# A change to a kernel

A Trainium2 kernel in raw Bass. Each change is traced through the code before it is run; then its result is given, and at the end why.

## The inputs

From the reference program:

~~~python
kernel_name = 'mk_decoder_postln_d2_seqx_r2_0e640f'
~~~

The reference program's inputs, by name, type and shape:

~~~text
x: float32 [8, 100, 512]
ctx_1024: float32 [8, 722, 512]
L0_attn_Wq: float32 [512, 512]
L0_attn_bq: float32 [512]
L0_attn_Wk: float32 [512, 512]
L0_attn_bk: float32 [512]
L0_attn_Wv: float32 [512, 512]
L0_attn_bv: float32 [512]
L0_attn_Wo: float32 [512, 512]
L0_attn_bo: float32 [512]
L0_xattn_WQ: float32 [512, 512]
L0_xattn_WK: float32 [512, 512]
L0_xattn_WV: float32 [512, 512]
L0_ffn_gate_w: float32 [512, 8]
L0_ffn_gate_b: float32 [8]
L0_ffn_w1: float32 [8, 512, 512]
L0_ffn_b1: float32 [8, 512]
L0_ffn_w2: float32 [8, 512, 512]
L0_ffn_b2: float32 [8, 512]
L0_ffn_w3: float32 [8, 512, 512]
L0_ffn_b3: float32 [8, 512]
L1_attn_Wq: float32 [512, 512]
L1_attn_Wk: float32 [512, 512]
L1_attn_Wv: float32 [512, 512]
L1_attn_Wo: float32 [512, 512]
L1_attn_W_down_kv: float32 [512, 128]
L1_attn_W_up_k: float32 [128, 512]
L1_attn_W_up_v: float32 [128, 512]
L1_xattn_Wq: float32 [1024, 512]
L1_xattn_bq: float32 [1024]
L1_xattn_Wk: float32 [1024, 512]
L1_xattn_bk: float32 [1024]
L1_xattn_Wv: float32 [1024, 512]
L1_xattn_bv: float32 [1024]
L1_xattn_Wo: float32 [512, 1024]
L1_xattn_bo: float32 [512]
L1_ffn_kernel: bfloat16 [512, 512]
L1_ffn_input_scale: float32 [1]
L1_ffn_kernel_scale: float32 [1]
L1_ffn_bias: bfloat16 [512]
~~~

## The kernel

This version passes the check below. Parts that the changes do not touch are left out, as marked.

~~~python
from contextlib import ExitStack
import numpy as np
import concourse.bass as bass
from concourse import mybir
ALU = mybir.AluOpType
ACT = mybir.ActivationFunctionType
AX = mybir.AxisListType
F32 = mybir.dt.float32
FR = mybir.dt.float32r
BF16 = mybir.dt.bfloat16
I32 = mybir.dt.int32
U32 = mybir.dt.uint32
P = 128
B, T, D = 8, 100, 512
S = 722
NH, HD = 16, 32
C = D // P
HPC = P // HD
N = B * T
HALF = N // 2
# ... lines 21 to 24 left out
E = 8
# ... lines 26 to 29 left out
XW = D + E
REGION = 896
MT = 20
SPARE = E * REGION
TOP = 229344
OWN = 8
ROWS = {"L0_attn_bq": 0, "L0_attn_bk": 1, "L0_attn_bv": 2, "L1_xattn_bq": 3, "L1_xattn_bk": 5,
        "L1_xattn_bv": 7, "L0_ffn_b1": 9, "L0_ffn_b2": 17, "L0_ffn_b3": 25}
NROWS = 33
# ... lines 39 to 70 left out
        self.hi, self.lo = hi, lo
# ... lines 72 to 77 left out
        last = pe.matmul(out, a, b, start=(n == 0), stop=(n == len(products) - 1))
    return last
def program(nc, g, out):
    ctx = ExitStack()
    with ctx:
        def sb(name, shape, dt=F32, where=ctx):
            return where.enter_context(nc.sbuf_tensor(name, shape, dt))
        def pair(name, shape, where=ctx):
            return Pair(sb(name + "_hi", shape, FR, where), sb(name + "_lo", shape, FR, where))
# ... lines 87 to 89 left out
        def sem(name):
            held.append(nc.alloc_semaphore(name=name))
            return held[-1]
# ... lines 93 to 96 left out
        ps = ctx.enter_context(nc.psum_tensor("ps", [P, 8, 512], F32))
        ident = sb("ident", [P, P])
        identR = sb("identR", [P, P], FR)
        BT = sb("bias_turned", [P, C, NROWS])
# ... lines 101 to 155 left out
        def tile_job(products, dst, rows=P, cols=HALF, bias=None, scale=1.0):
            return (lambda pe, bank: emit_products(pe, bank, products),
                    lambda bank: bank[0:rows, 0:cols], dst, bias, scale)
        def flip_job(blocks, dst, rows=P, cols=512, bias=None):
# ... lines 160 to 165 left out
        def turn_weight(w, dst, nrow=C, ncol=C):
# ... lines 167 to 173 left out
        def project(wT, src, dst, bias=None, scale=1.0, kc=C, mc=C):
# ... lines 175 to 203 left out
        def fold_stage(name, chunks, a_rows, b_rows, dst, b_pair=None, extras=(), extra_jobs=()):
            where = ExitStack()
            RAW = 3
# ... lines 207 to 291 left out
            made, added, stat, aggr = (sem(f"{name}_{s}") for s in ("made", "added", "stat", "aggr"))
# ... lines 293 to 401 left out
        natural = lambda w, r=C: w.rearrange("(r p) i -> p r i", p=P)
# ... lines 403 to 411 left out
        ph = ExitStack()
# ... lines 413 to 428 left out
        for key, at in ROWS.items():
# ... lines 430 to 477 left out
        def value_jobs(srcT, w, dst, kc=C):
# ... lines 479 to 507 left out
        def attention_stage(name, q, k, v, yT, masked, decay, phase, rows_landed=None, plus=None, sync=None, share_at=None):
# ... lines 509 to 538 left out
            with nc.Block() as block:
# ... lines 540 to 559 left out
                    def turn(b, rs):
                        for r in rs:
                            key = ("w", b, r)
                            pe.wait_ge(ex, unit(b, r))
                            ring_free(pe, key)
                            for c in range(C):
                                mm = nc.tensor.transpose(bank(key)[0:T, c * T:(c + 1) * T],
                                                         E_[:, b % 2, r, c, :], ident[0:T, 0:T])
                            mm.then_inc(tp, 1)
# ... lines 569 to 667 left out
                def _(act):
# ... lines 669 to 680 left out
                    def keep(key):
                        kind, b, r = key
                        act.wait_ge(tp, at[key] + 1)
                        rows_ = T if kind == "w" else P
                        if kind == "w" and b >= 2 and r == 0:
                            act.wait_ge(summed, b - 1)
                        if kind == "s" and b >= 2:
                            act.wait_ge(yn, b - 1)
                        to = aT[:, b % 2, r, :, :] if kind == "w" else share[:, b % 2, :, :]
                        nc.scalar.activation(to, bank(key)[0:rows_, :].rearrange("p (c t) -> p c t", c=C),
                                             ACT.Identity).then_inc(kept, 1)
# ... lines 692 to 713 left out
        def rope_stage():
            made, biased, swapped, t1s, t2s, added = (sem("rope_" + s) for s in (
# ... lines 716 to 721 left out
            table = lambda t: t[:, :].unsqueeze(1).to_broadcast([P, HALF // T, T])
            by_batch = lambda a: a.rearrange("p (b t) -> p b t", t=T)
            with nc.Block() as block:
# ... lines 725 to 743 left out
                def _(act):
                    for n, (w, m, h, q) in enumerate(jobs):
# ... lines 746 to 748 left out
                        nc.scalar.activation(f[:, n % 4, :], ps[:, n % 4, 0:HALF], ACT.Identity,
                                             bias=brow("L0_attn_bq" if q else "L0_attn_bk")(m)).then_inc(biased, 1)
# ... lines 751 to 762 left out
                def _(dve):
                    nc.vector.tensor_copy(causal[:], causal_f.unsqueeze(1).to_broadcast([T, C, T])).then_inc(masked, 1)
                    for n, (w, m, h, q) in enumerate(jobs):
# ... lines 766 to 772 left out
                        to = (qf if q else kf)[:, m, h * HALF:(h + 1) * HALF]
# ... lines 774 to 777 left out
        RAWS = 5
# ... lines 779 to 781 left out
        ctx_landed = [[nc.alloc_semaphore(name=f"ctx{l}_landed{i}") for i in range(RAWS)] for l in range(2)]
        def load_context(sp, layer, b):
            whole = (KT - 1) * P
            landed = ctx_landed[layer][b % RAWS]
# ... lines 786 to 826 left out
        RING = 3
# ... lines 828 to 830 left out
        def context_rows(name, qT, aT_out, scale, phase):
# ... lines 832 to 836 left out
            landed = ctx_landed[0]
# ... lines 838 to 842 left out
            def tile_kept(eng, b, j):
# ... lines 844 to 847 left out
            with nc.Block() as block:
# ... lines 849 to 855 left out
                def _(pe):
                    def turn(b, js):
                        for j in js if b < B else ():
                            n = KT * b + j
                            if j == 0:
                                pe.wait_ge(landed[b % RAWS], 32 * (b // RAWS + 1))
                            if n >= RING:
                                tile_kept(pe, (n - RING) // KT, (n - RING) % KT)
                            for c in range(C):
                                mm = nc.tensor.transpose(ps[:, n % RING, c * P:c * P + keys(j)],
                                                         raw[b % RAWS][0:keys(j), j, c * P:(c + 1) * P],
                                                         ident[0:keys(j), 0:keys(j)])
                            mm.then_inc(turned, 1)
# ... lines 869 to 886 left out
                    def value(b, c):
# ... lines 888 to 891 left out
                        for j in range(KT):
                            mm = nc.tensor.matmul(ps[:, VB, c * T:(c + 1) * T],
                                                  raw[b % RAWS][0:keys(j), j, c * P:(c + 1) * P],
                                                  pT[0:keys(j), b % 2, j, :], start=j == 0, stop=j == KT - 1,
                                                  skip_group_check=True)
# ... lines 897 to 915 left out
                def _(act):
# ... lines 917 to 925 left out
                    def expo(b):
# ... lines 927 to 930 left out
                        nc.scalar.activation(pn[:, b % 2, :], scores_of(), ACT.Exp, bias=st[:, b % 2, 1:2], scale=scale,
                                             accum_out=st[:, b % 2, 2:3]).then_inc(ex, 1)
# ... lines 933 to 991 left out
        def context_columns(name, qT, aT_out, scale, phase, rowsum, qbk, rows_landed, beside):
# ... lines 993 to 998 left out
            landed = ctx_landed[1]
# ... lines 1000 to 1005 left out
            def tile_kept(eng, b, j):
# ... lines 1007 to 1009 left out
            with nc.Block() as block:
# ... lines 1011 to 1017 left out
                def _(pe):
                    def turn(b, js):
                        for j in js if b < B else ():
                            n = KT * b + j
                            if j == 0:
                                pe.wait_ge(landed[b % RAWS], 32 * (b // RAWS + 1))
                            if n >= RING:
                                tile_kept(pe, (n - RING) // KT, (n - RING) % KT)
                            for c in range(C):
                                mm = nc.tensor.transpose(ps[:, n % RING, c * P:c * P + keys(j)],
                                                         raw[b % RAWS][0:keys(j), j, c * P:(c + 1) * P],
                                                         ident[0:keys(j), 0:keys(j)])
                            mm.then_inc(turned, 1)
# ... lines 1031 to 1041 left out
                    def value(b, c):
# ... lines 1043 to 1046 left out
                        for j in range(KT):
                            mm = nc.tensor.matmul(ps[:, VB, c * T:(c + 1) * T],
                                                  raw[b % RAWS][0:keys(j), j, c * P:(c + 1) * P],
                                                  pT[0:keys(j), b % 2, j, :], start=j == 0, stop=j == KT - 1,
                                                  skip_group_check=True)
# ... lines 1052 to 1073 left out
                def _(act):
                    def keep(b, js):
                        for j in js if b < B else ():
                            if j in BY_DVE:
                                continue
                            act.wait_ge(turned, KT * b + j + 1)
                            if b >= 2 and j == 0:
                                act.wait_ge(scored, 2 * (b - 1))
                            nc.scalar.activation(ct[b % 2][:, :, j * P:j * P + keys(j)], tile_of(b, j),
                                                 ACT.Identity).then_inc(ct_act, 1)
                    def expo(b):
                        act.wait_ge(less, b + 1)
                        for j in range(KT):
                            ins = nc.scalar.activation(pk[:, b % 2, j, :], pk[:, b % 2, j, :], ACT.Exp,
                                                       bias=st[:, b % 2, 1, j:j + 1], scale=scale)
                        ins.then_inc(ex, 1)
                    def keep_a(b):
                        act.wait_ge(used, b + 1)
                        nc.scalar.activation(aT_out[:, :, b * T:(b + 1) * T],
                                             ps[:, VB, 0:C * T].rearrange("p (c t) -> p c t", c=C),
                                             ACT.Identity).then_inc(a_kept, 1)
# ... lines 1095 to 1107 left out
                def _(dve):
                    def keep(b, js):
                        for j in js if b < B else ():
                            if j not in BY_DVE:
                                continue
                            dve.wait_ge(turned, KT * b + j + 1)
                            if b >= 2 and j == BY_DVE[0]:
                                dve.wait_ge(scored, 2 * (b - 1))
                            nc.vector.tensor_copy(ct[b % 2][:, :, j * P:j * P + keys(j)], tile_of(b, j)
                                                  ).then_inc(ct_dve, 1)
                    def shift(b):
                        for i, rows_, j0, j1 in PARTS:
# ... lines 1120 to 1122 left out
                            nc.vector.tensor_tensor(
# ... lines 1124 to 1126 left out
                                ALU.add).then_inc(shifted, 1)
                        dve.wait_ge(shifted, 2 * (b + 1))
                        nc.vector.tensor_reduce(st[:, b % 2, 0, :], pk[:, b % 2], AX.X, ALU.max).then_inc(peak, 1)
                        dve.wait_ge(peak, b + 1)
                        nc.vector.tensor_scalar(st[:, b % 2, 1, :], st[:, b % 2, 0, :], -scale, None,
                                                ALU.mult).then_inc(less, 1)
                    def share(b):
# ... lines 1134 to 1136 left out
                        nc.vector.tensor_reduce(st[:, b % 2, 0, :], pk[:, b % 2], AX.X, ALU.add).then_inc(sums, 1)
# ... lines 1138 to 1140 left out
                        nc.vector.tensor_tensor(pT[:, b % 2], pk[:, b % 2],
                                                st[:, b % 2, 2, :].unsqueeze(2).to_broadcast([P, KT, T]),
                                                ALU.mult).then_inc(even, 1)
                    def count(b):
                        dve.wait_ge(summed, b + 1)
                        nc.vector.tensor_copy(rowsum[:, b:b + 1], ps[0:T, 5, 0:1]).then_inc(counted, 1)
# ... lines 1147 to 1174 left out
        rk, rv = (sb_at("l1_raw_" + n, [P, C, D], turned_at + 4 * C * D * i) for i, n in enumerate("kv"))
        rq_at = TOP - 4 * C * D
        rq = sb_at("l1_raw_q", [P, C, D], rq_at)
        rd, ru = (sb_at("l1_raw_" + n, [P, C, P], rq_at - 4 * C * P * (i + 1)) for i, n in enumerate(("down", "up_k")))
        rw = bo_rows[:].rearrange("p (c d) -> p c d", c=C)
        pq = Pair(*(sb_at("l1_pq_" + half, [P, C, D], shelf_at + 4 * C * D * i, FR) for i, half in enumerate(("hi", "lo"))))
        pu, pw = (Pair(*(sb_at(f"l1_{n}_{half}", [P, 1, D], turned_at + 4 * D * (C + 2 * i + j), FR)
                         for j, half in enumerate(("hi", "lo")))) for i, n in enumerate(("pu", "pw")))
        chunked = lambda t: Pair(*(h[:, 0, :].rearrange("l (c d) -> l c d", c=C) for h in (t.hi, t.lo)))
        picks_at = rq_at - 4 * 2 * C * P - 4 * C * (HD + P)
        prep_at = picks_at - 4 * C * (D + 2 * LAT)
        sT = sb_at("l1_sT", [P, C, D], prep_at)
        wd = Pair(*(sb_at("l1_wd_" + half, [P, C, LAT], prep_at + 4 * C * (D + LAT * i), FR) for i, half in enumerate(("hi", "lo"))))
# ... lines 1188 to 1210 stand in the diff
        wq1 = sb_at("x1_wq", [P, HC, D], second_at)
        wk1 = (sb_at("x1_wk0", [P, C, D], second_at + 4 * HC * D), sb_at("x1_wk1", [P, C, D], xT_at + 4 * HC * D))
        woT = sb_at("x1_woT", [P, HC, D], turned_at)
        rows3 = sb_at("x1_rows", [3 * HD, D], shelf_at)
        in_wo1, in_wv1, in_wq1, in_wk1, in_decay, in_kv, in_qup = (nc.alloc_semaphore(name="x1_" + n) for n in (
            "in_wo", "in_wv", "in_wq", "in_wk", "in_decay", "in_kv", "in_qup"))
        PER = C * N // XW
        rows_own = sb_at("rows_own", [P, OWN, XW], shelf_at)
        def rows_of_tile(i):
            if i < OWN:
                return rows_own[:, i, :]
            half = xT.hi if i < OWN + PER else xT.lo
# ... lines 1223 to 1229 stand in the diff
        route = sb("route", [P, 4 * E * E + 2 * E + MT * (2 * E + 1)], F32, gt)
        early32, early = sb("earlier32", [T, T], F32, gt), sb("earlier", [T, T], BF16, gt)
        ones = sb("ones", [T, P], BF16, gt)
        lg = sb("logits", [E, B, T], F32, gt)
        gs = sb("gate_stat", [E, 3, B], F32, gt)
# ... lines 1235 to 1240 left out
        ind = sb("chosen", [T, B, E], F32, gt)
        indh = sb("chosen_half", [T, B, E], BF16, gt)
        spot = sb("spot", [T, B, E], F32, gt)
        spot2 = sb("spot2", [T, B, E], F32, gt)
        place = sb("place", [T, 2, B], F32, gt)
# ... lines 1246 to 1252 stand in the diff
                       ("expert", E), ("row", MT)):
            tables[key] = route[:, at0:at0 + n]
            at0 += n
        chain, mm_s, lg_s = sem("gate_chain"), sem("gate_mm"), sem("gate_act")
        routed = (nc.alloc_semaphore(name="in_route"), 32)
        assert nc.sbuf_base <= TOP - 4 * HC * D
        def fold_loads(sp):
            sp.dma_start(wo1[:], natural(g["L1_xattn_Wo"])).then_inc(in_wo1, 16)
# ... lines 1261 to 1264 left out
            for i in range(2):
                sp.dma_start(wk1[i][:], natural(g["L1_xattn_Wk"][i * C * P:(i + 1) * C * P, :])).then_inc(in_wk1, 16)
# ... lines 1267 to 1269 left out
        col = lambda key, k: BT[:, k % C, ROWS[key] + k // C:ROWS[key] + k // C + 1]
        folded, fold_kept = sem("folded"), sem("fold_kept")
        FOLD = ([("turn", c) for c in range(HC)] + [("n1", m) for m in range(C)] + [("rows", 0), ("m1", 0), ("cols", 0), ("bvo", 0)]
                + [("m1", m) for m in range(1, C)])
        fold_at = {u: n for n, u in enumerate(FOLD)}
# ... lines 1275 to 1281 stand in the diff
            @block.vector
            def _(dve):
                done = [0]
                def step(ins):
                    ins.then_inc(chain, 1)
                    done[0] += 1
                    dve.wait_ge(chain, done[0])
# ... lines 1289 to 1327 left out
                by = lambda t, n: t.rearrange("p (i e) -> p i e", e=n)
                dve.wait_ge(mm_s, 5)
                step(nc.vector.tensor_copy(count[:, 0, :], ps[:, 4, 0:E]))
                NS = REGION // P
                step(nc.vector.tensor_tensor(by(grid[:, 0:E * NS], NS),
# ... lines 1333 to 1351 stand in the diff
                step(nc.vector.tensor_reduce(tf[:, 2, :], tmp, AX.X, ALU.max))
                step(nc.vector.tensor_tensor(mine[:], across(tables["expert"], MT), down(tf[:, 2, :], MT), ALU.is_equal))
                step(nc.vector.scalar_tensor_tensor(tf[:, 3, :], tf[:, 2, :], float(REGION), tables["row"],
                                                    ALU.mult, ALU.add))
# ... lines 1356 to 1384 stand in the diff
                    mm = emit_products(nc.tensor, ps[0:E, h, 0:HALF],
                                       [(gw[:, k, :], xf[:, k, h * HALF:(h + 1) * HALF]) for k in range(C)])
                    mm.then_inc(mm_s, 1)
                def fold(*kinds):
                    for n in (fold_at[u] for u in kinds):
                        fold_one(n)
                def fold_one(n):
# ... lines 1392 to 1417 left out
                    elif kind == "cols":
                        pe.wait_ge(fold_kept, fold_at["rows", 0] + 1)
                        for i in range(2):
                            for c in range(C):
                                nc.tensor.matmul(bank[:, i * C + c:i * C + c + 1], rows3[:, c * P:(c + 1) * P],
                                                 ident[0:3 * HD, i * HD:i * HD + 1], start=True, stop=True,
                                                 skip_group_check=True)
# ... lines 1425 to 1454 left out
            def _(act):
                for h in range(2):
                    act.wait_ge(mm_s, h + 1)
                    nc.scalar.activation(lg[:, 4 * h:4 * h + 4, :].rearrange("e b t -> e (b t)"), ps[0:E, h, 0:HALF],
                                         ACT.Identity, bias=gb[:]).then_inc(lg_s, 1)
                act.wait_ge(chain, CH["sub"])
                nc.scalar.activation(lg[:], lg[:], ACT.Exp).then_inc(lg_s, 1)
                for n, (kind, m) in enumerate(FOLD):
                    act.wait_ge(folded, n + 1)
                    bank = fold_bank(n)
                    if kind == "rows":
                        to, src = rows3[:, :], bank[0:3 * HD, :]
                    elif kind == "cols":
                        nc.scalar.activation(aux[:], bank[:, 0:C], ACT.Identity)
                        nc.scalar.activation(uz[:], bank[:, C:2 * C], ACT.Identity)
                        to, src = bb[:], bank[:, 2 * C:2 * C + 1]
                    elif kind == "bvo":
                        to, src = bvo[:], bank
                    else:
                        to, src = {"turn": woT, "n1": n1, "m1": m1}[kind][:, m, :], bank
                    nc.scalar.activation(to, src, ACT.Identity).then_inc(fold_kept, 1)
# ... lines 1476 to 1484 stand in the diff
                    gather(sp, i)
            @block.gpsimd
            def _(pool):
                pool.wait_ge(cleared, 16)
                pool.wait_ge(chain, CH["placed"])
                for b in range(B):
                    for c in range(2):
                        nc.gpsimd.indirect_dma_start(
                            rows_dram, bass.IndirectOffsetOnAxis(places[:, c, b:b + 1], 0), xa[0:T, b, :], None
# ... lines 1494 to 1618 stand in the diff
                    elif 0 <= n - PREP_AT - 2 < len(PREP):
                        at = n - PREP_AT - 2
                        dve.wait_ge(prep_hi, at + 1)
# ... lines 1622 to 1634 stand in the diff
        in_picks, in_ro = nc.alloc_semaphore(name="in_picks"), (nc.alloc_semaphore(name="in_ro"), 16)
        def attention_loads(sp):
            sp.dma_start(picks[:], g["picks"]).then_inc(in_picks, 16)
            sp.dma_start(spreads[:], g["spreads"]).then_inc(in_picks, 16)
            sp.dma_start(ro[:], natural(g["L1_attn_Wo"])).then_inc(in_ro[0], 16)
# ... lines 1640 to 1646 stand in the diff
        ph.close()
        free_semaphores()
        PIECE = C * D // B
        k_tmp = [sb(f"k_quant{i}", [P, PIECE], F32, late) for i in range(2)]
# ... lines 1651 to 1654 left out
        ph = ExitStack()
# ... lines 1656 to 1670 left out
        def late_loads(sp):
            context_ahead(1, 2)(sp)
            sp.dma_start(bo_rows[:], g["L1_xattn_bo"].partition_broadcast(P)).then_inc(in_bo1, 16)
            sp.dma_start(kq[:].rearrange("p (c d) -> p c d", c=C), natural(g["L1_ffn_kernel"])).then_inc(in_f8[0], 16)
# ... lines 1675 to 1686 left out
        halves, ones = sem("m1_halves"), sem("ones1")
        def split_high(act):
            nc.scalar.activation(m1p.hi[:, :, :], m1[:], ACT.Identity).then_inc(halves, 1)
            nc.scalar.activation(uzp.hi[:, :, :], whole_u, ACT.Identity).then_inc(halves, 1)
        def split_low(dve):
            dve.wait_ge(halves, 1)
            nc.vector.tensor_tensor(m1p.lo[:, :, :], m1[:], m1p.hi[:, :, :].bitcast(F32), ALU.subtract).then_inc(halves, 1)
            dve.wait_ge(halves, 3)
            nc.vector.tensor_tensor(uzp.lo[:, :, :], whole_u, uzp.hi[:, :, :].bitcast(F32), ALU.subtract).then_inc(halves, 1)
# ... lines 1696 to 1698 left out
            nc.vector.tensor_tensor(sc_in[:, 2:3], sc_in[:, 0:1], sc_k[:, 0:1], ALU.mult).then_inc(ones, 1)
# ... lines 1700 to 1703 left out
        ph = ExitStack()
# ... lines 1705 to 1712 left out
        k_step = sem("kernel_step")
# ... lines 1714 to 1740 left out
        rounded, scaled_in, step_s, tps, cps, mms, evs, bss, wide, ident_s = (sem("f8_" + s) for s in (
# ... lines 1742 to 1746 left out
        with nc.Block() as block:
            @block.scalar
            def _(act):
                def scale_in(b):
                    nc.scalar.activation(x16[:, b, :], x[0:T, b, :], ACT.Identity).then_inc(rounded, 1)
# ... lines 1752 to 1756 left out
                for b in range(B):
                    act.wait_ge(tps, b + 1)
                    bank = ps[:, b % 2, :].bitcast(BF16)
                    nc.scalar.activation(xqT[:, :, b * T:(b + 1) * T],
                                         bank[:, 0:C * T].rearrange("p (c t) -> p c t", c=C),
                                         ACT.Identity).then_inc(cps, 1)
# ... lines 1763 to 1768 left out
            def _(dve):
                def finish(b):
                    dve.wait_ge(evs, b + 1)
                    nc.vector.tensor_tensor(y16[:, b, :], y16[:, b, :], bias16[0:T, :], ALU.add).then_inc(bss, 1)
# ... lines 1773 to 1849 left out
~~~

## The check

Each version is built for the chip and then run in the instruction-level simulator with its race detector on. The run must end, and the outputs must be finite and agree with the reference within bounds. A version can fail by a data race, a semaphore race, a deadlock, NaN or inf, wrong values, a read of memory that it has not written, or a refusal by the build. The simulator fills memory that was never written with NaN and refuses most reads of bytes that still belong to an earlier tile.

## Change 1, to the kernel above

~~~diff
--- before.py
+++ after.py
@@ -1188,23 +1188,23 @@
         ro = sb_at("l1_ro", [P, C, D], rq_at)
         ph = ExitStack()
         indT = sb("indT", [E, N], FR, ph)
-        Vn = pair("v_natural", [E, D], ph)
+        chosen_tile = sb("chosen_tile", [MT, N], FR, ph)
+        Vn = pair("v_natural", [MT, D], ph)
         ff = ExitStack()
         NL = 3
         w_at = nc.sbuf_base
-        w = sb("ffn_w", [P, 2, NL, C, D], F32, ff)
-        bias = sb("ffn_bias", [P, 2, NL, D], F32, ff)
+        SLOTS = 6
+        w = sb("ffn_w", [P, SLOTS, C, D], F32, ff)
         expert_w = [g[f"L0_ffn_w{i}"].rearrange("e (c p) o -> p e c o", p=P) for i in (1, 2, 3)]
-        expert_b = [g[f"L0_ffn_b{i}"] for i in (1, 2, 3)]
-        w_landed = [sem(f"ffn_landed{l}") for l in range(NL)]
-        WHOLE = 2 * 16
-        def load_layer(r, l, expert):
-            if r:
-                nc.sync.wait_ge(w_landed[l], WHOLE * r)
-            nc.sync.dma_start(w[:, r % 2, l, :, :], expert_w[l][:, bass.ds(expert, 1)].rearrange("p a c o -> p (a c) o")
-                              ).then_inc(w_landed[l], 16)
-            nc.sync.dma_start(bias[:, r % 2, l, :], expert_b[l][bass.ds(expert, 1), :].to_broadcast([P, D])
-                              ).then_inc(w_landed[l], 16)
+        units = [(t - l, l) for t in range(MT + NL - 1) for l in range(NL) if 0 <= t - l < MT]
+        unit_at = {u: n for n, u in enumerate(units)}
+        w_landed = [sem(f"ffn_landed{s}") for s in range(SLOTS)]
+        def expert_of(sp, i):
+            return sp.value_load(table[0:1, 0, i:i + 1], min_val=0, max_val=E - 1)
+        def load_unit(sp, n, expert):
+            i, l = units[n]
+            sp.dma_start(w[:, n % SLOTS, :, :], expert_w[l][:, bass.ds(expert, 1)].rearrange("p a c o -> p (a c) o")
+                         ).then_inc(w_landed[n % SLOTS], 16)
         second_at = w_at + 4 * NL * C * D
         wo1 = sb_at("x1_wo", [P, C, 2 * D], xT_at)
         wv1 = sb_at("x1_wv", [P, HC, D], TOP - 4 * HC * D)
@@ -1223,7 +1223,9 @@
             at = (i - OWN) % PER * XW
             return half[:, :, :].rearrange("p c n -> p (c n)")[:, at:at + XW].bitcast(F32)
         places = sb("places", [T, 2, B], U32, ff)
-        table = sb("tile_table", [P, 5, MT], I32, ff)
+        table = sb("tile_table", [P, 2, MT], I32, ff)
+        bsel = sb("tile_bias", [P, C, MT, NL], F32, ff)
+        mineT = sb("tile_expert_turned", [E, MT], FR, ff)
         mine = sb("tile_expert", [P, MT, E], F32, ff)
         scattered = sem("rows_scattered")
         gt = ExitStack()
@@ -1246,7 +1248,9 @@
         count = sb("count", [P, 5, E], F32, gt)
         grid = sb("grid", [P, MT * E], F32, gt)
         grid2 = sb("grid2", [P, MT * E], F32, gt)
-        tf = sb("tile_f", [P, 6, MT], F32, gt)
+        tf = sb("tile_f", [P, 4, MT], F32, gt)
+        picked = sb("picked_bias", [P, MT, NL, E], F32, gt)
+        turning = sb("turning", [E, MT, E], F32, gt)
         tables = {}
         at0 = 0
         for key, n in (("base", E), ("steps", E * (REGION // P)), ("before", E * E), ("tile", MT * E),
@@ -1275,7 +1279,7 @@
         fold_bank = lambda n: ps[:, (7, 0, 1)[n % 3], :]
         gathered = [sem(f"rows_gathered{i}") for i in range(MT)]
         def gather(sp, i):
-            row = sp.value_load(table[0:1, 2, i:i + 1], min_val=0, max_val=SPARE)
+            row = sp.value_load(table[0:1, 1, i:i + 1], min_val=0, max_val=SPARE)
             sp.dma_start(rows_of_tile(i), rows_dram[bass.ds(row, P), :]).then_inc(gathered[i], 16)
         with nc.Block() as block:
             CH = {}
@@ -1333,19 +1337,16 @@
                                              count[:, 0, :].unsqueeze(2).to_broadcast([P, E, NS]),
                                              by(tables["steps"], NS), ALU.is_gt))
                 step(nc.vector.tensor_reduce(count[:, 1, :], by(grid[:, 0:E * NS], NS), AX.X, ALU.add))
-                tiles_of, begin, full, rank = (count[:, n, :] for n in range(1, 5))
+                tiles_of, begin, full = (count[:, n, :] for n in range(1, 4))
                 square = by(grid[:, 0:E * E], E)
                 across = lambda t, n=E: t.unsqueeze(1).to_broadcast([P, n, E])
                 down = lambda t, n: t.unsqueeze(2).to_broadcast([P, n, E])
                 step(nc.vector.tensor_scalar(full, tiles_of, 1.0, None, ALU.min))
                 step(nc.vector.tensor_tensor(square, by(tables["before"], E), across(tiles_of), ALU.mult))
                 step(nc.vector.tensor_reduce(begin, square, AX.X, ALU.add))
-                step(nc.vector.tensor_tensor(square, by(tables["before"], E), across(full), ALU.mult))
-                step(nc.vector.tensor_reduce(rank, square, AX.X, ALU.add))
                 opened, tmp = by(grid[:, :], E), by(grid2[:, :], E)
                 step(nc.vector.tensor_tensor(opened, across(begin, MT), by(tables["tile"], E), ALU.is_le))
                 step(nc.vector.tensor_tensor(opened, opened, across(full, MT), ALU.mult))
-                step(nc.vector.tensor_reduce(tf[:, 0, :], opened, AX.X, ALU.add))
                 step(nc.vector.tensor_tensor(tmp, opened, across(begin, MT), ALU.mult))
                 step(nc.vector.tensor_reduce(tf[:, 1, :], tmp, AX.X, ALU.max))
                 step(nc.vector.tensor_tensor(tmp, opened, across(tables["expert"], MT), ALU.mult))
@@ -1356,29 +1357,21 @@
                 step(nc.vector.scalar_tensor_tensor(tf[:, 3, :], tf[:, 1, :], float(-P), tf[:, 3, :],
                                                     ALU.mult, ALU.add))
                 step(nc.vector.tensor_scalar(tf[:, 3, :], tf[:, 3, :], float(SPARE), None, ALU.min))
-                same = by(grid2[:, 0:E * E], E)
-                step(nc.vector.tensor_tensor(same, across(rank), down(tables["expert"], E), ALU.is_equal))
-                step(nc.vector.tensor_tensor(same, same, across(full), ALU.mult))
-                step(nc.vector.tensor_tensor(square, same, across(tables["expert"]), ALU.mult))
-                step(nc.vector.tensor_reduce(tf[:, 4, 0:E], square, AX.X, ALU.add))
-                step(nc.vector.tensor_tensor(same, across(rank), down(tables["expert"], E), ALU.is_le))
-                step(nc.vector.tensor_tensor(same, same, across(tiles_of), ALU.mult))
-                step(nc.vector.tensor_reduce(tf[:, 5, 0:E], same, AX.X, ALU.add))
-                step(nc.vector.tensor_tensor(full, tables["expert"],
-                                             tf[:, 0, MT - 1:MT].to_broadcast([P, E]), ALU.subtract))
-                step(nc.vector.tensor_scalar(full, full, -1.0, float(MT), ALU.is_ge, ALU.mult))
-                step(nc.vector.tensor_tensor(tf[:, 5, 0:E], tf[:, 5, 0:E], full, ALU.add))
-                step(nc.vector.tensor_scalar(tf[:, 5, 0:E], tf[:, 5, 0:E], float(MT), None, ALU.min))
-                nc.vector.tensor_scalar(table[:, 0, :], tf[:, 0, :], float(WHOLE), None, ALU.mult)
-                nc.vector.tensor_copy(table[:, 2:3, :], tf[:, 3:4, :])
-                nc.vector.tensor_copy(table[:, 3:5, 0:E], tf[:, 4:6, 0:E])
-                step(nc.vector.tensor_scalar(tf[:, 1, :], tf[:, 0, :], 1.0, None, ALU.subtract))
-                step(nc.vector.tensor_copy(table[:, 1:2, :], tf[:, 1:2, :]))
-                step(nc.vector.tensor_scalar(table[:, 1, :], table[:, 1, :], 1, None, ALU.bitwise_and))
+                nc.vector.tensor_copy(table[:, 0:1, :], tf[:, 2:3, :])
+                step(nc.vector.tensor_copy(table[:, 1:2, :], tf[:, 3:4, :]))
                 CH["table"] = done[0]
                 dve.wait_ge(mm_s, 6)
                 for h in range(2):
                     step(nc.vector.tensor_copy(indT[:, h * HALF:(h + 1) * HALF], ps[0:E, 5 + h, 0:HALF]))
+                first_bias = ROWS["L0_ffn_b1"]
+                for c in range(C):
+                    of_expert = BT[:, c, first_bias:first_bias + NL * E].rearrange("p (l e) -> p l e", e=E)
+                    step(nc.vector.tensor_tensor(picked[:], mine[:].unsqueeze(2).to_broadcast([P, MT, NL, E]),
+                                                 of_expert.unsqueeze(1).to_broadcast([P, MT, NL, E]), ALU.mult))
+                    step(nc.vector.tensor_reduce(bsel[:, c], picked[:], AX.X, ALU.add))
+                step(nc.vector.tensor_tensor(turning[:], mine[0:E], ident[0:E, 0:E].unsqueeze(1).to_broadcast([E, MT, E]),
+                                             ALU.mult))
+                step(nc.vector.tensor_reduce(mineT[:], turning[:], AX.X, ALU.max))
             @block.tensor
             def _(pe):
                 for h in range(2):
@@ -1476,9 +1469,8 @@
             @block.sync
             def _(sp):
                 sp.wait_ge(chain, CH["table"])
-                expert = sp.value_load(table[0:1, 3, 0:1], min_val=0, max_val=E - 1)
-                for l in range(NL):
-                    load_layer(0, l, expert)
+                for n in range(NL):
+                    load_unit(sp, n, expert_of(sp, units[n][0]))
                 sp.wait_ge(scattered, 16 * 2 * B)
                 sp.wait_ge(folded, fold_at["bvo", 0] + 1)
                 for i in range(OWN):
@@ -1494,125 +1486,170 @@
                         ).then_inc(scattered, 16)
         gt.close()
         RING = 3
-        h_rows = sb("ffn_h", [P, NL - 1, D], F32, ff)
-        hT = sb("ffn_hT", [P, RING, C, P], F32, ff)
-        y = sb("ffn_y", [P, 2, D], F32, ff)
-        gates = sb("ffn_gates", [P, MT, E], F32, ff)
-        made = [sem(f"ffn_made{l}") for l in range(NL)]
-        added = [sem(f"ffn_added{l}") for l in range(NL)]
-        turned, kept, gated, rect, used, v_hi, v_lo = (sem("ffn_" + s) for s in (
-            "turned", "kept", "gated", "relu", "used", "v_hi", "v_lo"))
-        units = [(t - l, l) for t in range(MT + NL - 1) for l in range(NL) if 0 <= t - l < MT]
-        LAG = 2
-        unit_at = {u: n for n, u in enumerate(units)}
+        xh, h1, h2 = (sb("ffn_" + n, [P, 2, C, P], F32, ff) for n in ("xh", "h1", "h2"))
+        into = (xh, h1, h2)
+        y = sb("ffn_y", [P, 2, C, P], F32, ff)
+        gates, gate = sb("ffn_gates", [P, 2, E], F32, ff), sb("ffn_gate", [P, 2, 1], F32, ff)
+        gate_row = sb("ffn_gate_row", [P, 2, P], F32, ff)
+        vT = sb("ffn_vT", [P, C, MT], F32, ff)
+        turned, kept, made, h1_kept, h2_kept, gated, gate_col, gate_rows, rows_kept, weighed, counted, v_flip, v_hi, v_lo, by_tile, tile_kept = (
+            sem("ffn_" + s) for s in ("turned", "kept", "made", "h1_kept", "h2_kept", "gated", "gate_col", "gate_rows",
+                                      "rows_kept", "weighed", "counted", "v_flip", "v_hi", "v_lo", "by_tile", "tile_kept"))
         summed, prep_hi, prep_lo = sem("kv_sum"), sem("prep_hi"), sem("prep_lo")
         PREP = [(chunked(pu), ru[:]), (chunked(pw), rw)] + [(pq[:, 2 * i:2 * i + 2, :], rq[:, 2 * i:2 * i + 2, :]) for i in range(2)]
         PREP_AT = unit_at[14, 0]
+        acc = lambda n: ps[:, n % RING, :].rearrange("p (m t) -> p m t", m=C)
+        grow = lambda i: ps[:, 6 + i % 2, 0:P]
+        def unit_made(eng, i, l):
+            eng.wait_ge(made, unit_at[i, l] + 1)
+        def unit_taken(eng, n):
+            i, l = units[n]
+            eng.wait_ge((h1_kept, h2_kept, weighed)[l], C * (i + 1))
         with nc.Block() as block:
             @block.sync
             def _(sp):
-                for r in range(1, E):
-                    expert = sp.value_load(table[0:1, 3, r:r + 1], min_val=0, max_val=E - 1)
-                    if r >= 2:
-                        through = sp.value_load(table[0:1, 4, r - 2:r - 1], min_val=1, max_val=MT)
-                    for l in range(NL):
-                        if r >= 2:
-                            sp.wait_ge(added[l], through)
-                        load_layer(r, l, expert)
-                    if r == 1:
-                        for i in range(OWN, MT):
-                            gather(sp, i)
-                        for to, key in ((rk, "Wk"), (rv, "Wv")):
-                            sp.dma_start(to[:], natural(g["L1_attn_" + key])).then_inc(in_kv, 16)
-                        sp.dma_start(rd[:], g["L1_attn_W_down_kv"].rearrange("(c p) l -> p c l", p=P)).then_inc(in_qup, 16)
-                        sp.dma_start(ru[:], g["L1_attn_W_up_k"].rearrange("l (c d) -> l c d", c=C)).then_inc(in_qup, 16)
-                        sp.dma_start(rw[:], g["L1_attn_W_up_v"].rearrange("l (c d) -> l c d", c=C)).then_inc(in_qup, 16)
-                        sp.dma_start(rq[:], natural(g["L1_attn_Wq"])).then_inc(in_qup, 16)
-                for l in range(NL):
-                    sp.wait_ge(w_landed[l], WHOLE * E)
+                last = [(rk, natural(g["L1_attn_Wk"]), in_kv), (rv, natural(g["L1_attn_Wv"]), in_kv),
+                        (rd, g["L1_attn_W_down_kv"].rearrange("(c p) l -> p c l", p=P), in_qup),
+                        (ru, g["L1_attn_W_up_k"].rearrange("l (c d) -> l c d", c=C), in_qup),
+                        (rw, g["L1_attn_W_up_v"].rearrange("l (c d) -> l c d", c=C), in_qup),
+                        (rq, natural(g["L1_attn_Wq"]), in_qup)]
+                more = OWN
+                for n in range(NL, len(units)):
+                    expert = expert_of(sp, units[n][0])
+                    if n >= SLOTS:
+                        sp.wait_ge(made, n - SLOTS + 1)
+                    load_unit(sp, n, expert)
+                    if n >= SLOTS - 1 and more < MT:
+                        gather(sp, more)
+                        more += 1
+                    elif more == MT and last:
+                        to, src, landed = last.pop(0)
+                        sp.dma_start(to if to is rw else to[:], src).then_inc(landed, 16)
+                for s in range(SLOTS):
+                    sp.wait_ge(w_landed[s], 16 * (len(units) // SLOTS))
             @block.tensor
             def _(pe):
-                parity, need = {}, {}
-                def turn(n):
-                    i, l = units[n]
-                    if l == 0:
-                        pe.wait_ge(gathered[i], 16)
-                        src = rows_of_tile(i)
+                def turn(i):
+                    pe.wait_ge(gathered[i], 16)
+                    if i >= 2:
+                        pe.wait_ge(kept, i - 1)
+                    for c in range(C):
+                        mm = nc.tensor.transpose(ps[:, 3 + i % 2, c * P:(c + 1) * P], rows_of_tile(i)[:, c * P:(c + 1) * P],
+                                                 ident[:, :])
+                    mm.then_inc(turned, 1)
+                def spread_gate(i):
+                    pe.wait_ge(gate_col, i + 1)
+                    if i >= 2:
+                        pe.wait_ge(rows_kept, i - 1)
                     else:
-                        pe.wait_ge(added[l - 1], i + 1)
-                        src = h_rows[:, l - 1, :]
-                    if n >= 2:
-                        pe.wait_ge(kept, n - 1)
-                    for c in range(C):
-                        mm = nc.tensor.transpose(ps[:, 3 + n % 2, c * P:(c + 1) * P], src[:, c * P:(c + 1) * P], ident[:, :])
-                    mm.then_inc(turned, 1)
+                        pe.wait_ge(tile_kept, 2)
+                    nc.tensor.matmul(grow(i), gate[:, i % 2, :].to_broadcast([P, P]), ident[:, :],
+                                     start=True, stop=True).then_inc(gate_rows, 1)
                 def layer(n):
                     i, l = units[n]
+                    pe.wait_ge(w_landed[n % SLOTS], 16 * (n // SLOTS + 1))
+                    if n >= RING:
+                        unit_taken(pe, n - RING)
                     if l == 0:
-                        parity[i] = pe.value_load(table[0:1, 1, i:i + 1], min_val=0, max_val=1)
-                        need[i] = pe.value_load(table[0:1, 0, i:i + 1], min_val=WHOLE, max_val=WHOLE * E)
-                    pe.wait_ge(w_landed[l], need[i])
-                    pe.wait_ge(kept, n + 1)
-                    if n >= RING:
-                        before, lb = units[n - RING]
-                        pe.wait_ge(added[lb], before + 1)
-                    for k in range(C):
-                        mm = nc.tensor.matmul(ps[:, n % RING, :], hT[:, n % RING, k, :],
-                                              w[:, bass.ds(parity[i], 1), l, k, :].rearrange("p a o -> p (a o)"),
-                                              start=k == 0, stop=k == C - 1)
-                    mm.then_inc(made[l], 1)
-                def total(i):
-                    pe.wait_ge(rect, i + 1)
-                    pe.wait_ge(gated, i + 1)
-                    nc.tensor.matmul(ps[0:E, 5, :], gates[:, i, :], y[:, i % 2, :], start=i == 0, stop=i == MT - 1
-                                     ).then_inc(used, 1)
+                        pe.wait_ge(kept, i + 1)
+                    for m in range(C):
+                        for k in range(C):
+                            if l and m == 0:
+                                pe.wait_ge((h1_kept, h2_kept)[l - 1], C * i + k + 1)
+                            mm = nc.tensor.matmul(acc(n)[:, m, :], w[:, n % SLOTS, k, m * P:(m + 1) * P],
+                                                  into[l][:, i % 2, k, :], start=k == 0, stop=k == C - 1,
+                                                  skip_group_check=True)
+                    mm.then_inc(made, 1)
                 turn(0)
-                for n in range(len(units) + LAG):
-                    if n + 1 < len(units):
-                        turn(n + 1)
-                    if n < len(units):
-                        layer(n)
-                    if n >= LAG and units[n - LAG][1] == NL - 1:
-                        total(units[n - LAG][0])
+                for n, (i, l) in enumerate(units):
+                    if n + 1 < len(units) and units[n + 1][1] == 0:
+                        turn(units[n + 1][0])
+                    if l == 1:
+                        spread_gate(i)
+                    layer(n)
+                    if n == 2:
+                        for h in range(2):
+                            nc.tensor.matmul(ps[0:MT, 5 + h, 0:HALF], mineT[:, :], indT[:, h * HALF:(h + 1) * HALF],
+                                             start=True, stop=True).then_inc(by_tile, 1)
+                pe.wait_ge(counted, C * MT)
+                for c in range(C):
+                    mm = nc.tensor.transpose(ps[0:MT, 5, c * P:(c + 1) * P], vT[:, c, :], ident[:, :])
+                mm.then_inc(v_flip, 1)
             @block.scalar
             def _(act):
-                def keep(n):
-                    i, l = units[n]
-                    act.wait_ge(turned, n + 1)
-                    if n >= RING:
-                        before, lb = units[n - RING]
-                        act.wait_ge(made[lb], before + 1)
-                    nc.scalar.activation(hT[:, n % RING, :, :], ps[:, 3 + n % 2, :].rearrange("p (c t) -> p c t", c=C),
-                                         ACT.Relu if l else ACT.Identity).then_inc(kept, 1)
-                def rectify(i):
-                    act.wait_ge(added[NL - 1], i + 1)
-                    nc.scalar.activation(y[:, i % 2, :], y[:, i % 2, :], ACT.Relu).then_inc(rect, 1)
-                for n in range(len(units) + LAG):
+                def keep(i):
+                    act.wait_ge(turned, i + 1)
+                    if i >= 2:
+                        unit_made(act, i - 2, 0)
+                    nc.scalar.activation(xh[:, i % 2, :, :], ps[:, 3 + i % 2, :].rearrange("p (c t) -> p c t", c=C),
+                                         ACT.Identity).then_inc(kept, 1)
+                def first_layer(n, i):
+                    act.wait_ge(made, n + 1)
+                    if i >= 2:
+                        unit_made(act, i - 2, 1)
+                    for m in range(C):
+                        nc.scalar.activation(h1[:, i % 2, m, :], acc(n)[:, m, :], ACT.Relu,
+                                             bias=bsel[:, m, i, 0:1]).then_inc(h1_kept, 1)
+                def total(i):
+                    for m in range(C):
+                        act.wait_ge(weighed, C * i + m + 1)
+                        nc.scalar.activation(y[:, i % 2, m, :], y[:, i % 2, m, :], ACT.Relu,
+                                             accum_out=vT[:, m, i:i + 1]).then_inc(counted, 1)
+                keep(0)
+                for n, (i, l) in enumerate(units):
+                    if n + 1 < len(units) and units[n + 1][1] == 0:
+                        keep(units[n + 1][0])
                     if 0 <= n - PREP_AT - 1 < len(PREP):
                         if n == PREP_AT + 1:
                             act.wait_ge(in_qup, 16 * 4)
                             act.wait_ge(summed, 1)
                         to, src = PREP[n - PREP_AT - 1]
                         nc.scalar.activation(to.hi, src, ACT.Identity).then_inc(prep_hi, 1)
-                    if n < len(units):
-                        keep(n)
-                    if n >= LAG and units[n - LAG][1] == NL - 1:
-                        rectify(units[n - LAG][0])
-                act.wait_ge(used, MT)
-                nc.scalar.activation(Vn.hi[:, :], ps[0:E, 5, :], ACT.Identity).then_inc(v_hi, 1)
+                    if l == 0:
+                        first_layer(n, i)
+                    elif l == 1:
+                        act.wait_ge(gate_rows, i + 1)
+                        if i >= 2:
+                            act.wait_ge(weighed, C * (i - 1))
+                        nc.scalar.activation(gate_row[:, i % 2, :], grow(i), ACT.Identity).then_inc(rows_kept, 1)
+                    elif l == NL - 1:
+                        total(i)
+                    if n == 2:
+                        for h in range(2):
+                            act.wait_ge(by_tile, h + 1)
+                            nc.scalar.activation(chosen_tile[:, h * HALF:(h + 1) * HALF], ps[0:MT, 5 + h, 0:HALF],
+                                                 ACT.Identity).then_inc(tile_kept, 1)
+                act.wait_ge(v_flip, 1)
+                nc.scalar.activation(Vn.hi[:, :], ps[0:MT, 5, :], ACT.Identity).then_inc(v_hi, 1)
             @block.vector
             def _(dve):
-                parity = {}
+                def second_layer(n, i):
+                    dve.wait_ge(made, n + 1)
+                    if i >= 2:
+                        unit_made(dve, i - 2, NL - 1)
+                    for m in range(C):
+                        nc.vector.tensor_scalar(h2[:, i % 2, m, :], acc(n)[:, m, :], bsel[:, m, i, 1:2], 0.0,
+                                                ALU.add, ALU.max).then_inc(h2_kept, 1)
+                def gate_of(i):
+                    dve.wait_ge(gated, i + 1)
+                    if i >= 2:
+                        dve.wait_ge(gate_rows, i - 1)
+                    nc.vector.tensor_reduce(gate[:, i % 2, :], gates[:, i % 2, :], AX.X, ALU.add).then_inc(gate_col, 1)
+                def weigh(n, i):
+                    dve.wait_ge(rows_kept, i + 1)
+                    if i >= 2:
+                        dve.wait_ge(counted, C * (i - 1))
+                    dve.wait_ge(made, n + 1)
+                    for m in range(C):
+                        nc.vector.scalar_tensor_tensor(y[:, i % 2, m, :], acc(n)[:, m, :], bsel[:, m, i, 2:3], gate_row[:, i % 2, :],
+                                                       ALU.add, ALU.mult).then_inc(weighed, 1)
                 for n, (i, l) in enumerate(units):
                     if l == 0:
-                        parity[i] = dve.value_load(table[0:1, 1, i:i + 1], min_val=0, max_val=1)
-                    dve.wait_ge(made[l], i + 1)
-                    if l == NL - 1 and i >= 2:
-                        dve.wait_ge(used, i - 1)
-                    dst = y[:, i % 2, :] if l == NL - 1 else h_rows[:, l, :]
-                    nc.vector.tensor_tensor(dst, ps[:, n % RING, :],
-                                            bias[:, bass.ds(parity[i], 1), l, :].rearrange("p a o -> p (a o)"),
-                                            ALU.add).then_inc(added[l], 1)
+                        gate_of(i)
+                    elif l == 1:
+                        second_layer(n, i)
+                    elif l == NL - 1:
+                        weigh(n, i)
                     if n == PREP_AT:
                         dve.wait_ge(in_kv, 32)
                         nc.vector.tensor_tensor(rk[:], rk[:], rv[:], ALU.add).then_inc(summed, 1)
@@ -1622,13 +1659,15 @@
                         to, src = PREP[at]
                         nc.vector.tensor_tensor(to.lo, src, to.hi.bitcast(F32), ALU.subtract).then_inc(prep_lo, 1)
                 dve.wait_ge(v_hi, 1)
-                nc.vector.tensor_tensor(Vn.lo[:, :], ps[0:E, 5, :], Vn.hi[:, :].bitcast(F32), ALU.subtract
+                nc.vector.tensor_tensor(Vn.lo[:, :], ps[0:MT, 5, :], Vn.hi[:, :].bitcast(F32), ALU.subtract
                                         ).then_inc(v_lo, 1)
             @block.gpsimd
             def _(pool):
                 for i in range(MT):
                     pool.wait_ge(gathered[i], 16)
-                    nc.gpsimd.tensor_tensor(gates[:, i, :], rows_of_tile(i)[:, D:XW], mine[:, i, :],
+                    if i >= 2:
+                        pool.wait_ge(gate_col, i - 1)
+                    nc.gpsimd.tensor_tensor(gates[:, i % 2, :], rows_of_tile(i)[:, D:XW], mine[:, i, :],
                                             ALU.mult).then_inc(gated, 1)
         ff.close()
         picks, spreads = sb_at("picks1", [P, C, HD], picks_at), sb_at("spreads1", [P, C, P], picks_at + 4 * C * HD)
@@ -1640,7 +1679,7 @@
             sp.wait_ge(in_picks, 32)
             sp.wait_ge(in_decay, 16)
         norm_stage("norm2", lambda pe, bank, b: emit_products(pe, bank, [
-            (indT[:, b * T:(b + 1) * T], Vn.hi[:, :]), (indT[:, b * T:(b + 1) * T], Vn.lo[:, :])]), x,
+            (chosen_tile[:, b * T:(b + 1) * T], Vn.hi[:, :]), (chosen_tile[:, b * T:(b + 1) * T], Vn.lo[:, :])]), x,
             sync=attention_loads, side=turn_weight(rk, sT) + [
                 tile_job([(sT[:, k, m * P:(m + 1) * P], rd[:, k, :]) for k in range(C)], wd[:, m, :], cols=LAT)
                 for m in range(C)])
~~~

### Trace

1. Contents of the diff, in order.
 - Allocations: `chosen_tile` [20, 800] and `Vn` [20, 512] go in `ph`. `w` becomes six slots and the row `bias` buffer goes. `w_landed` is now one semaphore per slot, and `units` moves up.
 - `table` shrinks to 2 rows, and `bsel` and `mineT` are new. `tf` shrinks to 4 rows, and `picked` and `turning` are new.
 - `gather` reads table row 1.
 - The gate block's vector chain loses the rank and run arithmetic and gains `bsel` and `mineT`. Its sync queue loads units 0 to 2.
 - The FFN block is rewritten on all five queues. It uses banks 0-2 for accumulators, 3-4 for turned rows, 5-6 for `by_tile`, and 6-7 for gate rows. The semaphores are `turned`, `kept`, `made`, `h1_kept`, `h2_kept`, `gated`, `gate_col`, `gate_rows`, `rows_kept`, `weighed`, `counted`, `v_flip`, `v_hi`, `v_lo`, `by_tile` and `tile_kept`.
 - norm2 multiplies by `chosen_tile` instead of `indT`.

2. Space. `w` keeps 6*4*512*4 = 49152 bytes, and `bias` frees 2*3*512*4 = 12288. `chosen_tile` adds 3200, `bsel` 960, `mineT` 80, `picked` 1920 and `turning` 640. The gate block therefore shrinks. In the FFN block, `xh`, `h1` and `h2` take 12288, `y` 4096, `gate_row` 1024 and `vT` 320, about 17.8 KB against the old 14976. With `bias` gone, that block shrinks as well. `second_at` still starts at slot 3, so units 0 to 2 leave `wq1` and `wk1[0]` alone.

3. Who fills `table`, `bsel` and `mineT`? `table[:, 0:1, :]` gets `tf[:, 2:3, :]`, the expert, and row 1 gets `tf[:, 3:4, :]`, the start row. The last copy is a `step`, and sync waits `CH["table"]`. The remaining `tf` indices are 1, 2 and 3, inside 4 rows. `count` indices 0 to 3 remain inside 5. For `bsel`, rows 9 to 32 of `BT` split as (l e), matching b1 at 9, b2 at 17 and b3 at 25. `picked` is [P, 20, 3, 8] and its reduction is [P, 20, 3], which fits `bsel[:, c]`. For `mineT`, partition e keeps only column e through `ident[0:E, 0:E]`, giving mine[t, e] at [e, t]. All are written before the block ends.

4. Unit order by hand. t=0 gives (0,0). t=1 gives (1,0), (0,1). t=2 gives (2,0), (1,1), (0,2). So n=0 is (0,0), n=1 is (1,0), n=2 is (0,1), n=3 is (2,0), n=4 is (1,1), n=5 is (0,2). The last is n=59, (19,2). The total is 60, and 60 // 6 = 10 loads per slot, so the closing waits want 160, which is what ten DMAs deliver.

5. Is a weight slot overwritten while it is read? Load n >= 6 waits `made >= n - 5`, which unit n-6 delivers. Load 6 waits `made >= 1`. Load 59 waits for 54, unit 53. Unit n-6 itself waited for its own `w_landed`, so no two loads of a slot are in flight. Gathers 8 to 19 issue at n=5 to 16, and the six late loads at n=17 to 22, ahead of the n=39 area where unit (14,0) uses them.

6. Accumulators. Bank n%3 is rewritten after `unit_taken(n - 3)`, with target C*(i+1) on the semaphore of that layer, one increment per m. For n=3, unit 0 is (0,0), so `h1_kept >= 4`. Within a bank each m group finishes its four k products before the next one starts. The Trainium skill's page on PSUM says a first matmul clears bits and not data, so finished groups keep their values.

7. Gate rows. `grow(i)` is bank 6 + i%2, and `by_tile` for h=1 writes bank 6. Could `grow(0)` and `by_tile` collide? `spread_gate` for i < 2 holds this line: `pe.wait_ge(tile_kept, 2)`. That orders bank 6 after the scalar copies of the `by_tile` results. The question then is who raises `tile_kept`, and when.

8. The increments. The scalar queue has, under `if n == 2:`, `act.wait_ge(by_tile, h + 1)` followed by the copy with `.then_inc(tile_kept, 1)`, for h=0 and 1. These are the only increments of `tile_kept`. `by_tile` is raised only on the tensor queue, also under `if n == 2:`, and that block stands after `layer(n)`.

9. Tensor queue by hand.
 - `turn(0)`.
 - n=0: unit 1 has l=0, so `turn(1)`; then `layer(0)`.
 - n=1: unit 2 is (0,1), so no turn; l=0, so no gate; `layer(1)`.
 - n=2: unit 3 is (2,0), so `turn(2)`, which waits `kept >= 1`, met by `keep(0)`. Then l == 1, so `spread_gate(0)`. It waits `gate_col >= 1`, met once pool multiplies tile 0 and vector reduces it. Since 0 < 2, it then waits `tile_kept >= 2`.

 `layer(2)` and the `by_tile` matmuls come later in the same queue. Waits on a queue are met in program order, so neither is issued.

10. Can anything else free it? `tile_kept` is 0 and is a fresh semaphore of this stage. At n=2 the scalar queue first does `keep(2)`, then, because l == 1, waits `gate_rows >= 1`. That comes from the very matmul `spread_gate(0)` has not issued. Even past that it would need `by_tile >= 1`. The tensor queue waits on scalar and scalar waits on tensor, with no other source for either count. The unit order does not move the gate after n=2, since step 4 fixed units[2] as (0,1). This is a cycle on every schedule and with all data.

11. Remaining places, briefly. Vector at n=2 enters `second_layer(2, 0)` and waits `made >= 3`, while only 2 arrive. Sync stops at load 8, which waits `made >= 3`. `gates` and `gate` rotate by two, with `gate_col >= i - 1` and `gate_rows >= i - 1` guarding reuse. Pool may finish tiles 0 and 1 and part of the rest, then stops as well. The tail reads `vT` only after `counted >= 80`, which is never reached. Registers for about seventy SP `value_load` calls depend on builder lines not printed.

12. Weighing. Nothing printed in the gate block shows a race or an unwritten read before the FFN block. The certain fault is the wait on `tile_kept` placed ahead of the tensor instructions that lead to it. The forecast is a hang at unit 2 of the FFN block, ahead of any wrong value.

Verdict before the run: it deadlocks (chance of passing: 2 in 100).

### Result

The version deadlocked.

~~~text
DeadlockException: Deadlock detected!
simulate(): machine quiescent with 17 timeline(s) still parked — deadlock:
  Core 0: ACT waits for PE, PE waits for ACT.
  Core 0: ACT is stuck at I-6834 (Activation, kernel.py:1614): ffn_gate_rows (Sem182) is 0 and must be >= 1. PE I-5426 (Matmult, kernel.py:1546) would add 1, but PE is stuck at it; 19 more instructions would add to it.
  Core 0: PE is
~~~

## Trying a fix

Steps 9 and 10 found this cycle. ACT's I-6834 needs `ffn_gate_rows` at 1 but finds 0; PE's stuck I-5426, `spread_gate(0)`, is the supplier. The cut message omits PE's wait: `tile_kept >= 2`. Both `n == 2` blocks must precede the gate handshake.

~~~diff
--- before.py
+++ after.py
@@ -1568,5 +1568,5 @@
                         spread_gate(i)
                     layer(n)
-                    if n == 2:
+                    if n == 0:
                         for h in range(2):
                             nc.tensor.matmul(ps[0:MT, 5 + h, 0:HALF], mineT[:, :], indT[:, h * HALF:(h + 1) * HALF],
@@ -1615,5 +1615,5 @@
                     elif l == NL - 1:
                         total(i)
-                    if n == 2:
+                    if n == 0:
                         for h in range(2):
                             act.wait_ge(by_tile, h + 1)
~~~

At n=0 PE issues `turn(1)`, `layer(0)` and both `by_tile` matmuls with no gate wait. ACT then keeps tile 1, finishes `first_layer` and raises `tile_kept` to 2, before either queue reaches n=2. Counts and space are unchanged; `mineT` and `indT` come from the previous block, and bank 6 keeps its guard. The rotations of two recount cleanly. A later race or numerical fault hidden by the hang remains the main risk. Chance of passing: 83 in 100.

The patched version passed the check.

The run confirms that moving both blocks removes the cycle, and the check found no second fault behind it; the patched version was not run on a chip. This cures the fault and keeps the guard on bank 6. The scalar copies now stand before `keep(2)`. Trip n == 1, or a place before both loops, would serve too by the code. The forecast's "before either queue reaches n=2" is false for PE: `layer(1)` needs `kept >= 2`, not `tile_kept`, so PE may arrive first and wait there.

## Why change 1 failed

A wait can be met only if every increment it counts can be issued without passing that wait, on its own queue or through another queue. The rule comes from the code's order of waits per queue. Before the change norm2 read `indT` directly, and there was no `tile_kept` wait or gate row to close such a cycle. A chip would hang too (not run): the debugging page of the Trainium skill names unsatisfiable semaphore waits as a cause of hangs.

The trace in hindsight. The verdict before the run was right. Steps 9 and 10 decided it, and they hold. Step 11's doubt about registers for `value_load` rested on unprinted builder lines; the build went through to simulation and the patched version keeps those calls, so it is settled for the build.

To carry over. When a one-time job in a software-pipelined loop feeds a wait, walk both queues at the first trip that waits and check that the job and its copy-out stand earlier in each queue than that wait and the waits that depend on it.
